# A change to a kernel

A Trainium2 kernel in raw Bass. Each change is traced through the code before it is run; then its result is given, and at the end why.

## The inputs

From the reference program:

~~~python
kernel_name = 'mk_conv_seq_d4_conv_nchw16_r4_045031'
~~~

The reference program's inputs, by name, type and shape:

~~~text
x: float32 [16, 16, 32, 32]
L0_conv_pn_g: float32 [1024]
L0_conv_pn_b: float32 [1024]
L0_conv_Wqk_p: float32 [1024, 2048]
L0_conv_Wv_p: float32 [1024, 1024]
L0_conv_conv_p_w: float32 [128, 1, 3, 3]
L0_conv_conv_p_b: float32 [128]
L0_conv_Wout_p: float32 [1024, 1024]
L0_conv_pln_g: float32 [1024]
L0_conv_pln_b: float32 [1024]
L0_conv_Wqk_w: float32 [1024, 2048]
L0_conv_wn_g: float32 [16384]
L0_conv_wn_b: float32 [16384]
L0_conv_Wv_w: float32 [16384, 1024]
L0_conv_conv_w_w: float32 [128, 1, 3, 3]
L0_conv_conv_w_b: float32 [128]
L0_conv_Wout_w: float32 [1024, 16384]
L1_conv_w1: float32 [16, 16, 3, 3]
L1_conv_b1: float32 [16]
L1_conv_w2: float32 [16, 16, 3, 3]
L1_conv_b2: float32 [16]
L2_conv_w1: float32 [16, 16, 3, 3]
L2_conv_b1: float32 [16]
L2_conv_w2: float32 [16, 16, 3, 3]
L2_conv_b2: float32 [16]
L3_conv_alpha_param: float32 []
L3_conv_beta_param: float32 []
~~~

## The kernel

This version passes the check below. Parts that the changes do not touch are left out, as marked.

~~~python
from contextlib import ExitStack
import concourse.bass as bass
from concourse import mybir
F32 = mybir.dt.float32
FR = mybir.dt.float32r
ALU = mybir.AluOpType
ACT = mybir.ActivationFunctionType
AX = mybir.AxisListType
P = 128
B, C, S = 16, 16, 32
HEADS = 8
PS = 8
PPW = S // PS
TOK = B * PPW * PPW
PD = PS * PS * C
WD = S * S * C
DH = PD // HEADS
KC = PD // P
TT = TOK // P
NBLK = TT * HEADS
BL = B // TT
G = 4
RG = S // G
WP = S + 2
ROWF = WP * B
ROW = S * B
NSLOT = 4
SLOTF = KC * 1024
PREFIX = ["q", "V0", "V1", "k", "V2", "V3", "V4", "v", "V5", "V6", "V7", "wq", "wk", "o"]
NV = WD // P // KC
NO = WD // 1024
V_FIRST = 8
STEPS = 10
NCH = 4
CC = C // NCH
HALF = ROW // 2
SLOTS = STEPS * NCH
LOOP_FROM = NCH + 3
LOOPS = (SLOTS + 1 - LOOP_FROM) // NCH
LOOP_END = LOOP_FROM + NCH * LOOPS
LN_EPS, D_EPS, DT = 1e-5, 1e-6, 0.01
LN2 = 0.6931471805599453
NCONV = 4
WB = 8
WAVES = S // WB
NPIECE = 4
QUAD = 32
def columns(w, layer):
    return (0 if w == 0 else WB * w - 1 - layer), (S if w == WAVES - 1 else WB * (w + 1) - 1 - layer)
def convs_after(s):
    if s == NO - 1:
        return [(WAVES - 1, layer) for layer in range(NCONV)]
    return [(w, s - G + 1 - G * w) for w in range(WAVES - 1) if 0 <= s - G + 1 - G * w < NCONV]
def halo_rows(eng, copy, shifts, w, layer, source, waits, halo_sem):
    a_, b_ = columns(w, layer)
    src, halo = source
    at = slice(a_ * B, b_ * B)
    cols = lambda part, g0, g1, dw: src[part, g0:g1, a_ + dw:b_ + dw, :].rearrange("p g w b -> p g (w b)")
    for semaphore, count in waits:
        eng.wait_ge(semaphore, count)
    for dw in shifts:
        copy(halo[dw * QUAD:(dw + 1) * QUAD, 1:G, at], cols(slice(P - QUAD, P), 0, G - 1, dw)).then_inc(halo_sem, 1)
    for n, dw in enumerate(shifts):
        eng.wait_ge(halo_sem, (w * NCONV + layer) * 2 * len(shifts) + n + 1)
        copy(halo[dw * QUAD:dw * QUAD + C, 0:G - 1, at], cols(slice(0, C), 1, G, dw)).then_inc(halo_sem, 1)
def pairs_done(w, layer, h):
    return (w * NCONV // 2 + layer // 2) * 2 + h + 1
PARAMS = [("pn_g", KC), ("pn_b", KC), ("pln_g", KC), ("pln_b", KC), ("wn_g", P), ("wn_b", P),
          ("cp_w", 9), ("cp_b", 1), ("cw_w", KC), ("cw_b", KC), ("conv_b", NCONV), ("alpha", 1), ("beta", 1),
          ("ident", P), ("mask", P), ("pool", P)]
COL, _at = {}, 0
for _n, _w in PARAMS:
    COL[_n] = (_at, _at + _w)
    _at += _w
NPARAM = _at
UX = ((1, "SV"), (-1, "-SV"))
UY = ((0, "2DV"), (1, "DV"), (-1, "DV"))
UXY = ((2, "DS"), (1, "2DS"), (-1, "-2DS"), (-2, "-DS"))
UYY = ((0, "6DD"), (1, "4DD"), (-1, "4DD"), (2, "DD"), (-2, "DD"))
UXX = ((0, "-2SS"), (2, "SS"), (-2, "SS"))
MATS = ["SV", "-SV", "DV", "2DV", "SS", "-2SS", "DS", "2DS", "-2DS", "-DS", "DD", "4DD", "6DD"]
NF = (S - 2) * B
EDGE_BANK = (3, 4, 0, 1)
NVM = 2 * len(MATS) * P
def build(nc, x_patch, x_window, x_conv, params, wqk_p, wv_p, wout_p, wqk_w, wv_w, wout_w,
          conv_band, conv_halo, vmats, edge, out):
    with ExitStack() as ctx:
        def sb(name, cols):
            return ctx.enter_context(nc.sbuf_tensor(name, [P, cols], F32))
        def sem(name):
            return ctx.enter_context(nc.semaphore(name))
        with ExitStack() as shared:
            vmr = shared.enter_context(nc.sbuf_tensor("vmr", [P, NVM], FR))
            u_parts = shared.enter_context(nc.sbuf_tensor("u_parts", [P, 2 * NCH * ROWF], FR))
        ring = sb("ring", NSLOT * SLOTF)
        prm = sb("prm", NPARAM)
# ... lines 97 to 100 left out
        reg_b = sb("reg_b", 2048)
# ... lines 102 to 107 left out
        bank = ctx.enter_context(nc.psum_tensor("bank", [P, 8, 512], F32))
        def par(name):
            a, b = COL[name]
            return prm[:, a:b]
# ... lines 112 to 128 left out
        at = [0]
        def sm(cols):
            at[0] += cols
            return small[:, at[0] - cols:at[0]]
        rstd_p, patch_part, patch_part2 = (reg_c[:, n * TOK:(n + 1) * TOK] for n in range(1, 4))
        wsum, wsq_sum, wrstd, pl_sum, pl_sq_sum, pl_rstd = (sm(B) for _ in range(6))
        pl = sm(KC * B)
        pl_sq = reg_f[:, 0:KC * B]
        pln = sm(KC * 2 * B)
        negmax, psum_exp, pinv = sm(NBLK), sm(NBLK), sm(NBLK)
        logit, lmax, wexp, wwt, omd, fct, line, ds, nds = (sm(2) for _ in range(9))
        eps_ln = sm(1)
        dst = sm(TOK // 4)
        wft = sm(KC * 2 * B)
        ld_patch, ld_prm, ld_win, ld_img = sem("ld_patch"), sem("ld_prm"), sem("ld_win"), sem("ld_img")
        ld_slot = [sem(f"ld_slot{r}") for r in range(NSLOT)]
        ld_band, ld_vm = sem("ld_band"), sem("ld_vm")
        pe = {n: sem("pe_" + n) for n in (
            "slot_used", "patch_mean", "patch_var", "win_mean", "pool", "win_var", "pl_mean", "pl_var", "qkv",
            "scores", "vt", "pt", "attn", "out", "ds", "conv", "fld1", "fld2", "edge", "chunk")}
        ve = {n: sem("ve_" + n) for n in (
            "order", "consts", "patch_part", "patch_centred", "fl", "win_sums", "win_centred", "win_sq_sums", "xw", "pl_sums",
            "pl_sq_sums", "pln", "negmax", "prob", "pf", "dsl", "stage", "conv", "bank_turn", "img",
            "clip1", "clip2", "num", "slope", "outer", "cross", "kh", "cliph", "diff", "clipd", "u", "pad", "fin", "halo", "u_in")}
        ac = {n: sem("ac_" + n) for n in (
            "order", "patch_sq", "patch_std", "fl", "win_sq", "win_std", "pl_std", "qkv", "vt", "exp", "pt", "rows",
            "wwk", "wv", "conv", "p2", "sqr", "lnw", "psq", "w15", "lnd", "inv", "beta", "x3", "hi", "halo", "u_in")}
        po = {n: sem("po_" + n) for n in ("zero", "stat", "bandz", "pick", "vm", "padz", "lo", "cxy", "m", "absum", "hn")}
        ld_last, st_out = [sem(f"ld_last{n}") for n in range(NPIECE)], sem("st_out")
        block = ctx.enter_context(nc.Block())
        stat = reg_e
        STATF = KC * B + B
        stat_v = [reg_e[:, 1024 + m * STATF:1024 + (m + 1) * STATF] for m in range(4)]
        CB = (RG + 2) * C
        bands = reg_c[:, 0:3 * NCONV * CB].rearrange("p (m n) -> p m n", n=CB)
        hmats = xw[:, 0:2 * NCONV * P].rearrange("p (m n) -> p m n", n=P)
        halo_of = {0: reg_e[:, :].rearrange("p (g n) -> p g n", g=G), 1: reg_f[:, :].rearrange("p (g n) -> p g n", g=G)}
        def halo_source(layer):
            return (xa4, halo_of[0]) if layer % 2 == 0 else (xb4, halo_of[1])
        def halo_waits(w, layer):
            if layer == 0:
                return [(ve["stage"], G * (w + 1)), (po["zero"], 4)]
            before = ve if layer % 2 == 0 else ac
            return [(before["conv"], pairs_done(w, layer - 1, 1))]
        la = [NVM + 2 * NCH * ROWF]
        def arena(cols):
            la[0] += cols
            return ring[:, la[0] - cols:la[0]]
        u = [reg_a[:, x * ROWF:(x + 1) * ROWF] for x in range(3)] + [reg_g[:, 0:ROWF]]
        u3 = lambda c: u[c].rearrange("p (w b) -> p w b", b=B)
        x3 = arena(NCH * ROW).rearrange("p (x n) -> p x n", x=NCH)
        edge_m = arena(P)
        dual = lambda cols: [arena(cols) for _ in range(2)]
        u_hi = [u_parts[:, c * ROWF:(c + 1) * ROWF] for c in range(NCH)]
        u_lo = [u_parts[:, (NCH + c) * ROWF:(NCH + c + 1) * ROWF] for c in range(NCH)]
        u_in = lambda c: u[c][:, B:(S + 1) * B]
        u_half = lambda c, half: u[c][:, B + half * HALF:B + (half + 1) * HALF]
        vm = ring[:, la[0]:la[0] + NVM]
        fld = dual(5 * NF)
        p2, cxy, mxy, slope = dual(NF), dual(NF), dual(NF), dual(NF)
        ab, abs_ = dual(2 * NF), dual(NF)
        num = dual(2 * NF)
        lnw, den = dual(NF), dual(2 * NF)
        kh = dual(2 * NF)
        hb, dif = ([reg_b[:, n * NF:(n + 1) * NF] for n in ns] for ns in ((0, 1), (2, 3)))
        assert la[0] <= NSLOT * SLOTF
        def bank_set(q):
            return 5 - 5 * q
        def fields_in(q, n, m=1):
            return bank[:, bank_set(q) + n:bank_set(q) + n + m, 0:NF]
        def mat(name, first):
            n = MATS.index(name) + (0 if first else len(MATS))
            return vmr[:, n * P:(n + 1) * P]
        def slot_ready(eng, k):
            eng.wait_ge(ld_slot[k % NSLOT], 16 * (k // NSLOT + 1))
        k0 = len(PREFIX)
        k1 = k0 + NV - V_FIRST
        U_PREFIX = V_FIRST + 2
        U_V = U_PREFIX + NV - V_FIRST
        U_ALL = U_V + NO
# ... lines 209 to 218 left out
        def _(sp):
            sp.dma_start(reg_a[:, :], x_patch).then_inc(ld_patch, 16)
            sp.dma_start(xw[:, 0:P * B], x_window).then_inc(ld_win, 16)
            vslot = 0
            for k, kind in enumerate(PREFIX + ["V"] * NSLOT):
                if k >= NSLOT:
                    sp.wait_ge(*released[k - NSLOT])
                if kind in ("q", "k"):
                    n0 = 0 if kind == "q" else PD
                    src = wqk_p.rearrange("(p k) n -> p k n", k=KC)[:, :, n0:n0 + PD]
                elif kind == "v":
                    src = wv_p.rearrange("(p k) n -> p k n", k=KC)
                elif kind == "o":
                    src = wout_p.rearrange("(h d) n -> d h n", d=DH)
                elif kind in ("wq", "wk"):
                    src = wqk_w[("wq", "wk").index(kind)].rearrange("p (k n) -> p k n", k=KC)
                else:
                    src = wv_w[vslot].rearrange("p (k n) -> p k n", k=KC)
                    vslot += 1
                sp.dma_start(slot[k % NSLOT], src).then_inc(ld_slot[k % NSLOT], 16)
            with sp.Fori(1, (NV - V_FIRST) // NSLOT) as i:
                for m in range(NSLOT):
                    sp.wait_ge(pe["slot_used"], i * NSLOT + (U_PREFIX + m - NSLOT + 1))
                    r = (k0 + m) % NSLOT
                    sp.dma_start(ring[:, r * SLOTF:(r + 1) * SLOTF], wv_w[i * NSLOT + (V_FIRST + m)]).then_inc(ld_slot[r], 16)
            with sp.Fori(0, NO // NSLOT - 1) as i:
                for m in range(NSLOT):
                    sp.wait_ge(pe["slot_used"], i * NSLOT + (U_V + m - NSLOT + 1))
                    r = (k1 + m) % NSLOT
                    sp.dma_start(ring[:, r * SLOTF:(r + 1) * SLOTF], wout_w[i * NSLOT + m]).then_inc(ld_slot[r], 16)
            for s_ in range(NO - NSLOT, NO):
                sp.wait_ge(pe["slot_used"], U_V + s_ - NSLOT + 1)
                r = (k1 + s_) % NSLOT
                if s_ < NO - 1:
                    sp.dma_start(ring[:, r * SLOTF:(r + 1) * SLOTF], wout_w[s_]).then_inc(ld_slot[r], 16)
            for n in range(NPIECE):
                sp.dma_start(ring[:, r * SLOTF + n * SLOTF // NPIECE:r * SLOTF + (n + 1) * SLOTF // NPIECE],
                             wout_w[NO - 1, :, n * SLOTF // NPIECE:(n + 1) * SLOTF // NPIECE]).then_inc(ld_last[n], 16)
            sp.wait_ge(pe["slot_used"], U_ALL)
            sp.dma_start(vm, vmats).then_inc(ld_vm, 16)
            sp.dma_start(edge_m, edge).then_inc(ld_vm, 16)
            for x in range(NCH):
                sp.wait_ge(ve["fin"], x + 1)
                sp.dma_start(out[x * P:(x + 1) * P, :], x3[:, x, :]).then_inc(st_out, 16)
            sp.wait_ge(st_out, 16 * NCH)
        @block.tensor
        def _(te):
            def used(ins):
                ins.then_inc(pe["slot_used"], 1)
            def all_sum(dst, src, ready, value, signal):
                te.wait_ge(ready, value)
                te.matmul(dst, ones[:, :], src, start=True, stop=True).then_inc(pe[signal], 1)
            def project_t(k, first, between=None):
                slot_ready(te, k)
# ... lines 273 to 286 left out
            def thin(k, lhs, b_, n0, start, stop, pieces=False):
                for c in range(KC):
                    if pieces and c % (KC // NPIECE) == 0:
                        te.wait_ge(ld_last[c // (KC // NPIECE)], 16)
                    for j in range(4):
                        ins = te.matmul(bank[32 * j:32 * j + 32, b_, n0:n0 + 256], lhs(c),
                                        slot[k % NSLOT][:, c, 256 * j:256 * j + 256],
                                        start=start and c == 0, stop=stop and c == KC - 1, skip_group_check=True)
                return ins
            def v_slot(s):
                k = PREFIX.index(f"V{s}")
                slot_ready(te, k)
                used(thin(k, lambda c: xw[:, (s * KC + c) * B:(s * KC + c) * B + 2 * B], 7, 0, s == 0, False))
# ... lines 300 to 306 left out
            def window_sums():
                te.wait_ge(ve["patch_centred"], 1)
                all_sum(bank[:, 0, 0:B], wsq_sum, ve["win_sq_sums"], 1, "win_var")
                all_sum(bank[:, 1, 0:B], pl_sum, ve["pl_sums"], 1, "pl_mean")
# ... lines 311 to 386 left out
            def conv(w, layer):
                a_, b_ = columns(w, layer)
                src, halo = halo_source(layer)
                out_ = lambda g: bank[:, g, 0:(b_ - a_) * B]
                for g in range(G):
                    if layer % 2:
                        te.wait_ge(ac["conv"], pairs_done(w, layer - 1, g // 2))
                    elif layer:
                        te.wait_ge(ve["conv"], pairs_done(w, layer - 1, g // 2))
                    elif w:
                        te.wait_ge(ve["conv"], pairs_done(w - 1, NCONV - 1, g // 2))
                    for dw in range(3):
                        te.matmul(out_(g), bands[:, layer * 3 + dw, C:C + P],
                                  src[:, g, a_ + dw:b_ + dw, :], start=(dw == 0), stop=False)
                te.wait_ge(ac["halo"], 2 * (w * NCONV + layer + 1))
                te.wait_ge(ve["halo"], 4 * (w * NCONV + layer + 1))
                for g in range(G):
                    te.matmul(out_(g), hmats[0:6 * C, layer + (NCONV if g == G - 1 else 0), :], halo[0:6 * C, g, a_ * B:b_ * B],
                              start=False, stop=True).then_inc(pe["conv"], 1)
            def chunk_rows(x, g, half):
                w0 = half * S // 2
                return te.matmul(bank[QUAD * g:QUAD * (g + 1), 4 + x, (1 - half) * HALF:(2 - half) * HALF],
                                 pick[:, x * QUAD:(x + 1) * QUAD],
                                 xa4[:, g, 1 + w0:1 + w0 + S // 2, :], start=True, stop=True, skip_group_check=True)
            for s_ in range(NO):
# ... lines 412 to 416 left out
                if s_ == NO - 1:
                    te.wait_ge(po["pick"], 1)
                    te.wait_ge(ve["conv"], pairs_done(WAVES - 2, NCONV - 1, 1))
                    for x in range(NCH):
                        te.wait_ge(ve["bank_turn"], NO + x + 1)
# ... lines 422 to 424 left out
                for w, layer in convs_after(s_):
# ... lines 426 to 429 left out
                    conv(w, layer)
            te.wait_ge(ac["u_in"], NCH)
            for h in range(2):
                te.wait_ge(ve["conv"], pairs_done(WAVES - 1, NCONV - 1, h))
                for x in range(NCH):
                    for g in (2 * h, 2 * h + 1):
                        ins = chunk_rows(x, g, 1)
                    if h:
                        ins.then_inc(pe["chunk"], 1)
            def stencil(dst, part, first, terms, high):
                p3 = part.rearrange("p (w b) -> p w b", b=B)
                for n, (off, m) in enumerate(terms):
                    last = te.matmul(dst[:, 0:NF], mat(m, first), p3[:, 2 + off:S + off, :],
                                     start=(high and n == 0), stop=(not high and n == len(terms) - 1))
                return last
            def fields(k, c, first, reuse):
                b1 = bank_set((c + 1) % 2)
                if first and c == 0:
                    te.wait_ge(ac["u_in"], NCH + 2)
                    te.wait_ge(ve["u_in"], 2)
                te.wait_ge(ac["hi"], k)
                if reuse:
                    te.wait_ge(ve["kh"], k - 2)
                for n, terms in enumerate((UX, UY, UXY)):
                    stencil(bank[:, b1 + n, :], u_hi[c], first, terms, True)
# ... lines 455 to 458 left out
                if reuse or c:
                    te.wait_ge(ve["clip2"], k - 1)
                for n, terms in enumerate((UYY, UXX)):
                    stencil(bank[:, 3 + n, :], u_hi[c], first, terms, True)
# ... lines 463 to 467 left out
                fields(c + 1, c, True, c >= 2)
            with te.Fori(1, STEPS) as i:
                for c in range(NCH):
                    fields(i * NCH + (c + 1), c, False, True)
            for x in range(NCH):
                if x < 2:
                    te.wait_ge(ve["clip2"], SLOTS)
                else:
                    te.wait_ge(ve["kh"], SLOTS - 1)
                te.wait_ge(ve["pad"], SLOTS - NCH + x + 1)
                te.matmul(bank[:, EDGE_BANK[x], :], edge_m, u_in(x), start=True, stop=True).then_inc(pe["edge"], 1)
        @block.vector
        def _(v):
            n_order = [0]
            def then(ins):
                n_order[0] += 1
                ins.then_inc(ve["order"], 1)
                v.wait_ge(ve["order"], n_order[0])
            def kb(row, k):
                return row.unsqueeze(1).to_broadcast([P, k, row.shape[1]])
# ... lines 488 to 498 left out
            then(v.tensor_scalar(mean, bank[:, 0, 0:TOK], 1.0 / PD, None, ALU.mult))
            v.tensor_tensor(fl, fl, kb(mean, KC), ALU.subtract).then_inc(ve["patch_centred"], 1)
            for w2 in range(2):
                ins = v.tensor_reduce(reg_g[:, w2 * 256:(w2 + 1) * 256],
# ... lines 503 to 518 left out
            v.wait_ge(pe["pool"], 1)
            v.tensor_tensor(xwk, xwk, kb(wsum, P), ALU.subtract).then_inc(ve["win_centred"], 1)
            for q in range(4):
                then(v.tensor_copy(pl[32 * q:32 * q + 32, :], bank[32 * q:32 * q + 32, 3, q * P:(q + 1) * P]))
# ... lines 523 to 536 left out
            then(v.tensor_tensor(xwk, xwk, par("wn_g").unsqueeze(2).to_broadcast([P, P, B]), ALU.mult))
            v.tensor_tensor(xwk, xwk, par("wn_b").unsqueeze(2).to_broadcast([P, P, B]), ALU.add).then_inc(ve["xw"], 1)
            v.wait_ge(ac["pl_std"], 1)
            then(v.reciprocal(pl_rstd, pl_rstd))
            then(v.tensor_tensor(pl3, pl3, kb(pl_rstd, KC), ALU.mult))
            then(v.tensor_tensor(pl3, pl3, par("pln_g").unsqueeze(2).to_broadcast([P, KC, B]), ALU.mult))
            v.tensor_tensor(pln.rearrange("p (k b) -> p k b", b=2 * B)[:, :, 0:B], pl3,
                            par("pln_b").unsqueeze(2).to_broadcast([P, KC, B]), ALU.add).then_inc(ve["pln"], 1)
            for n in range(4):
                v.wait_ge(pe["scores"], n + 1)
                if n == 0:
                    v.wait_ge(ac["qkv"], 12)
                then(v.scalar_tensor_tensor(prob[:, 4 * n:4 * n + 4, :],
                                            bank[:, n, :].rearrange("p (i k) -> p i k", k=P), DH ** -0.5,
                                            kb(par("mask"), 4), ALU.mult, ALU.add))
            v.tensor_reduce(negmax, prob, AX.X, ALU.max, negate=True).then_inc(ve["negmax"], 1)
            v.wait_ge(ac["vt"], 4)
            then(v.tensor_scalar(reg_g[:, :], reg_f[:, :], par("cp_w")[:, 4:5], par("cp_b"), ALU.mult, ALU.add))
# ... lines 555 to 588 left out
            v.wait_ge(pe["slot_used"], U_PREFIX)
            v.wait_ge(ac["wwk"], 1)
            qk = reg_b[:, 256:512]
            then(v.tensor_tensor(qk, bank[:, 6, 0:256], reg_b[:, 0:256], ALU.mult))
            then(v.tensor_reduce(logit, qk.rearrange("p (h d) -> p h d", h=2), AX.X, ALU.add))
            then(v.tensor_scalar(logit, logit, DH ** -0.5, None, ALU.mult))
            then(v.tensor_reduce(lmax, logit.unsqueeze(2), AX.X, ALU.max))
            v.tensor_tensor(logit, logit, lmax, ALU.subtract).then_inc(ve["dsl"], 1)
            v.wait_ge(ac["wwk"], 2)
            then(v.tensor_reduce(lmax, wexp.unsqueeze(2), AX.X, ALU.add))
            then(v.reciprocal(lmax, lmax))
# ... lines 600 to 609 left out
            then(v.tensor_scalar(reg_b[:, 0:64], ones[:, 0:64], ds[:, 0:1], None, ALU.mult))
            v.tensor_scalar(reg_b[:, 64:128], ones[:, 0:64], ds[:, 1:2], None, ALU.mult).then_inc(ve["dsl"], 1)
            v.wait_ge(pe["ds"], 1)
            for t in range(TT):
# ... lines 614 to 618 left out
            for t in range(TT):
# ... lines 620 to 623 left out
                v.tensor_tensor(xv, xv, tr.rearrange("p w (g b) -> p w g b", b=BL), ALU.add).then_inc(ve["img"], 1)
            v.wait_ge(ac["wv"], 1)
            wv_s, w0, t1, t2 = (reg_b[:, 256 * n:256 * n + 256] for n in range(4))
            for h in range(2):
# ... lines 628 to 635 left out
            v.tensor_tensor(wft, t1, t2, ALU.add).then_inc(ve["bank_turn"], NSLOT)
            def conv(w, layer):
                a_, b_ = columns(w, layer)
                for h in range(2):
                    v.wait_ge(pe["conv"], (w * NCONV + layer) * G + 2 * h + 2)
                    xv = xa4[:, 2 * h:2 * h + 2, 1 + a_:1 + b_, :]
                    v.scalar_tensor_tensor(
                        xv, bank[:, 2 * h:2 * h + 2, 0:(b_ - a_) * B].rearrange("p g (w b) -> p g w b", b=B),
                        par("conv_b")[:, layer:layer + 1], xv, ALU.add, ALU.add).then_inc(ve["conv"], 1)
            for s_ in range(NO):
                i, m = s_ // NSLOT, s_ % NSLOT
# ... lines 647 to 650 left out
                xv = xa4[:, m, 1 + WB * i:1 + WB * (i + 1), :]
                v.tensor_tensor(xv, xv, tr.rearrange("p (w b) -> p w b", b=2 * B)[:, :, 0:B],
                                ALU.add).then_inc(ve["stage"], 1)
                for w, layer in convs_after(s_):
                    halo_rows(v, v.tensor_copy, (1, 2), w, layer, halo_source(layer), halo_waits(w, layer), ve["halo"])
                    if layer % 2:
                        conv(w, layer)
            def f(par_, n, m=1):
                return fld[par_][:, n * NF:(n + m) * NF]
            def slot_step(k, q, c, new, old, end, first=False):
                n = 1 - q
                if old:
                    v.wait_ge(po["m"], k - 1)
                    v.tensor_tensor(num[n][:, 0:NF], mxy[n], fields_in(n, 2)[:, 0, :], ALU.subtract).then_inc(ve["num"], 1)
                if new:
                    v.wait_ge(pe["fld1"], k)
                    v.tensor_scalar(f(q, 0, 3).rearrange("p (x n) -> p x n", x=3), fields_in(q, 0, 3), 10.0, -10.0,
                                    ALU.min, ALU.max).then_inc(ve["clip1"], 1)
                if old:
                    v.wait_ge(ve["num"], k - 1)
                    v.wait_ge(po["hn"], k - 1)
                    v.wait_ge(ac["inv"], k - 1)
                    v.tensor_tensor(kh[n].rearrange("p (x n) -> p x n", x=2), num[n].rearrange("p (x n) -> p x n", x=2),
                                    fields_in(n, 0, 2), ALU.mult).then_inc(ve["kh"], 1)
                if new:
                    v.wait_ge(pe["fld2"], k)
                    v.tensor_scalar(f(q, 3, 2).rearrange("p (x n) -> p x n", x=2), bank[:, 3:5, 0:NF], 10.0, -10.0,
                                    ALU.min, ALU.max).then_inc(ve["clip2"], 1)
                    v.wait_ge(ac["sqr"], k)
                    v.scalar_tensor_tensor(slope[q], fields_in(q, 1)[:, 0, :], 1.0, p2[q],
                                           ALU.add, ALU.add).then_inc(ve["slope"], 1)
                    v.wait_ge(ve["clip2"], k)
                    v.scalar_tensor_tensor(ab[q].rearrange("p (x n) -> p x n", x=2), fields_in(q, 0, 2), 1.0,
                                           f(q, 3, 2).rearrange("p (x n) -> p x n", x=2),
                                           ALU.add, ALU.mult).then_inc(ve["outer"], 1)
                if end:
                    v.wait_ge(ac["beta"], k - 2)
                    v.scalar_tensor_tensor(dif[q], kh[q][:, 0:NF], par("alpha"), hb[q],
                                           ALU.mult, ALU.add).then_inc(ve["diff"], 1)
                if old:
                    v.wait_ge(ve["kh"], k - 1)
                    v.tensor_scalar(kh[n], kh[n], 5.0, -5.0, ALU.min, ALU.max).then_inc(ve["cliph"], 1)
                if end:
                    v.wait_ge(ve["diff"], k - 2)
                    v.tensor_scalar(dif[q], dif[q], 1.0, -1.0, ALU.min, ALU.max).then_inc(ve["clipd"], 1)
                if new:
                    v.wait_ge(po["cxy"], k)
                    v.scalar_tensor_tensor(cxy[q], cxy[q], -2.0, f(q, 2), ALU.mult, ALU.mult).then_inc(ve["cross"], 1)
                if end:
                    v.wait_ge(ve["clipd"], k - 2)
                    if first:
                        v.wait_ge(ac["x3"], k - 2)
                    inner = u[c][:, 2 * B:S * B]
                    v.scalar_tensor_tensor(inner, dif[q], DT, inner,
                                           ALU.mult, ALU.add).then_inc(ve["u"], 1)
                    v.wait_ge(ve["u"], k - 2)
                    v.tensor_copy(u3(c)[:, 1:S + 1:S - 1, :], u3(c)[:, 2:S:S - 3, :]).then_inc(ve["pad"], 1)
            for n in ("alpha", "beta"):
                then(v.scalar_tensor_tensor(par(n), par(n), -1.0, par(n), ALU.mult, ALU.max))
            for x in range(1, NCH, 2):
                v.wait_ge(pe["chunk"], NCH + x + 1)
                v.tensor_copy(u_half(x, 1), bank[:, 4 + x, 0:HALF]).then_inc(ve["u_in"], 1)
            finished = ((0,), (1,), (2, 3))
            for k in range(1, LOOP_FROM):
                slot_step(k, k % 2, (k - 3) % NCH, True, k > 1, k > 2, True)
            with v.Fori(1, LOOPS + 1) as i:
                for m in range(NCH):
                    slot_step(i * NCH + (m + 3), (m + 3) % 2, m, True, True, True)
            for k in range(LOOP_END, SLOTS + 3):
                slot_step(k, k % 2, (k - 3) % NCH, k <= SLOTS, k <= SLOTS + 1, True, False)
                for x in finished[k - SLOTS] if k >= SLOTS else ():
                    v.wait_ge(pe["edge"], x + 1)
                    v.wait_ge(ac["x3"], x + 1)
                    v.scalar_tensor_tensor(x3[:, x, :], bank[:, EDGE_BANK[x], :], 0.7, x3[:, x, :],
                                           ALU.mult, ALU.add).then_inc(ve["fin"], 1)
        @block.scalar
        def _(a):
            a.dma_start(prm[:, :], params).then_inc(ld_prm, 16)
            nc.scalar.preload_act_table_set("sqrt_and_others")
            a.wait_ge(ve["consts"], 1)
            a.wait_ge(ve["patch_centred"], 1)
            a.activation(reg_b[:, :], reg_a[:, :], ACT.Square).then_inc(ac["patch_sq"], 1)
            a.wait_ge(pe["patch_var"], 1)
            a.activation(rstd_p, bank[:, 1, 0:TOK], ACT.Sqrt, bias=eps_ln, scale=1.0 / PD).then_inc(ac["patch_std"], 1)
            a.wait_ge(ld_prm, 16)
            for c in range(KC):
                a.wait_ge(ve["fl"], c + 1)
                a.activation(fl[:, c, :], fl[:, c, :], ACT.Identity, bias=par("pn_b")[:, c:c + 1]).then_inc(ac["fl"], 1)
            a.wait_ge(ve["win_centred"], 1)
            a.activation(reg_g[:, :], xw[:, 0:P * B], ACT.Square).then_inc(ac["win_sq"], 1)
            for n in range(4):
                if n == 2:
                    a.wait_ge(pe["win_var"], 1)
                    a.activation(wrstd, bank[:, 0, 0:B], ACT.Sqrt, bias=eps_ln, scale=1.0 / WD).then_inc(ac["win_std"], 1)
                a.wait_ge(pe["qkv"], n + 1)
                a.activation(reg_c[:, n * 512:(n + 1) * 512], bank[:, 4 + n % 2, :], ACT.Copy).then_inc(ac["qkv"], 1)
            a.wait_ge(po["zero"], 1)
            a.dma_start(xa4[:, :, 1:S + 1, :], x_conv.rearrange("p (g w b) -> p g w b", g=G, b=B)).then_inc(ld_img, 16)
            for n in range(4):
                a.wait_ge(pe["qkv"], 4 + n + 1)
                a.activation(reg_d[:, n * 512:(n + 1) * 512], bank[:, 4 + n % 2, :], ACT.Copy).then_inc(ac["qkv"], 1)
            a.wait_ge(pe["pl_var"], 1)
            a.activation(pl_rstd, bank[:, 2, 0:B], ACT.Sqrt, bias=eps_ln, scale=1.0 / PD).then_inc(ac["pl_std"], 1)
            for n in range(4):
                a.wait_ge(pe["qkv"], 8 + n + 1)
                a.activation(reg_e[:, n * 512:(n + 1) * 512], bank[:, 4 + n % 2, :], ACT.Copy).then_inc(ac["qkv"], 1)
            for n in range(4):
                a.wait_ge(pe["vt"], n + 1)
                a.activation(reg_f[:, n * 512:(n + 1) * 512], bank[:, 4 + n % 2, :], ACT.Copy).then_inc(ac["vt"], 1)
            a.wait_ge(ve["negmax"], 1)
            for i in range(NBLK):
                a.activation(prob[:, i, :], prob[:, i, :], ACT.Exp, bias=negmax[:, i:i + 1],
                             accum_out=psum_exp[:, i:i + 1]).then_inc(ac["exp"], 1)
            for n in range(4):
                a.wait_ge(pe["pt"], n + 1)
                a.activation(reg_b[:, n * 512:(n + 1) * 512], bank[:, 4 + n % 2, :], ACT.Copy).then_inc(ac["pt"], 1)
            a.wait_ge(pe["slot_used"], U_PREFIX)
            a.activation(reg_b[:, 0:256], bank[:, 6, 256:512], ACT.Copy).then_inc(ac["wwk"], 1)
            a.wait_ge(ve["dsl"], 1)
            a.activation(wexp, logit, ACT.Exp).then_inc(ac["wwk"], 1)
            for n in range(4):
                a.wait_ge(pe["out"], n + 1)
                a.activation(reg_c[:, n * 512:(n + 1) * 512], bank[:, 4 + n % 2, :], ACT.Copy).then_inc(ac["rows"], 1)
            a.wait_ge(pe["slot_used"], U_V)
            a.wait_ge(ve["img"], TT)
            a.activation(reg_b[:, 0:256], bank[:, 7, 0:256], ACT.Copy).then_inc(ac["wv"], 1)
            nc.scalar.preload_act_table_set("natural_log_exp_and_others")
            for w, layer in [c for s_ in range(NO) for c in convs_after(s_)]:
                a_, b_ = columns(w, layer)
                halo_rows(a, lambda o, i: a.activation(o, i, ACT.Copy), (0,), w, layer, halo_source(layer),
                          halo_waits(w, layer), ac["halo"])
                if (w, layer) == (WAVES - 1, 0):
                    a.wait_ge(po["padz"], 2)
                    for x in range(NCH):
                        a.wait_ge(pe["chunk"], x + 1)
                        a.activation(u_half(x, 0), bank[:, 4 + x, HALF:2 * HALF], ACT.Copy).then_inc(ac["u_in"], 1)
                if layer % 2:
                    continue
                for h in range(2):
                    a.wait_ge(pe["conv"], (w * NCONV + layer) * G + 2 * h + 2)
                    a.activation(xb4[:, 2 * h:2 * h + 2, 1 + a_:1 + b_, :],
                                 bank[:, 2 * h:2 * h + 2, 0:(b_ - a_) * B].rearrange("p g (w b) -> p g w b", b=B),
                                 ACT.Relu, bias=par("conv_b")[:, layer:layer + 1]).then_inc(ac["conv"], 1)
            def u_there(c):
                a.wait_ge(ac["u_in"], NCH + c // 2 + 1)
                if c % 2:
                    a.wait_ge(ve["u_in"], c // 2 + 1)
            def high(k, c, later):
                if not later:
                    u_there(c)
                    a.activation(u_hi[c], u[c], ACT.Copy).then_inc(ac["hi"], 1)
                    return
                a.wait_ge(ve["pad"], k - NCH)
                a.wait_ge(pe["fld2"], k - NCH)
                a.activation(u_hi[c][:, B:(S + 1) * B], u_in(c), ACT.Copy).then_inc(ac["hi"], 1)
            def slot_step(k, q, new, end, c, first=False):
                if c is not None:
                    high(k + 1, c, not first or k >= NCH)
                if end:
                    a.wait_ge(ve["cliph"], k - 2)
                    a.activation(hb[q], kh[q][:, NF:2 * NF], ACT.Copy, scale=par("beta")).then_inc(ac["beta"], 1)
                if not new:
                    return
                a.wait_ge(ve["clip1"], k)
                a.activation(p2[q], fld[q][:, 0:NF], ACT.Square).then_inc(ac["p2"], 1)
                a.activation(fields_in(q, 0, 3), fld[q][:, 0:3 * NF].rearrange("p (x n) -> p x n", x=3),
                             ACT.Square).then_inc(ac["sqr"], 1)
                a.wait_ge(ve["slope"], k)
                a.activation(lnw[q], slope[q], ACT.Ln, bias=D_EPS).then_inc(ac["lnw"], 1)
                a.activation(den[q][:, 0:NF], slope[q], ACT.Square).then_inc(ac["psq"], 1)
                a.wait_ge(ac["lnw"], k)
                a.activation(den[q][:, NF:2 * NF], lnw[q], ACT.Exp, bias=LN2, scale=1.5).then_inc(ac["w15"], 1)
                a.wait_ge(ac["psq"], k)
                a.wait_ge(ac["w15"], k)
                a.activation(den[q], den[q], ACT.Ln, bias=D_EPS).then_inc(ac["lnd"], 1)
                a.wait_ge(ve["outer"], k)
                a.wait_ge(ac["lnd"], k)
                a.activation(fields_in(q, 0, 2), den[q].rearrange("p (x n) -> p x n", x=2), ACT.Exp,
                             scale=-1.0).then_inc(ac["inv"], 1)
                if first and k <= NCH:
                    a.activation(x3[:, k - 1, :], u_in(k - 1), ACT.Copy, scale=0.3).then_inc(ac["x3"], 1)
            for x in (0, 2):
                a.wait_ge(pe["chunk"], NCH + x + 1)
                a.activation(u_half(x, 1), bank[:, 4 + x, 0:HALF], ACT.Copy).then_inc(ac["u_in"], 1)
            high(1, 0, False)
            for k in range(1, LOOP_FROM):
                slot_step(k, k % 2, True, k > 2, k % NCH, True)
            with a.Fori(1, LOOPS + 1) as i:
                for m in range(NCH):
                    slot_step(i * NCH + (m + 3), (m + 3) % 2, True, True, (m + 3) % NCH)
            for k in range(LOOP_END, SLOTS + 3):
                slot_step(k, k % 2, k <= SLOTS, True, k % NCH if k < SLOTS else None)
        @block.gpsimd
        def _(p):
            p.memset(xa[:, :], 0.0).then_inc(po["zero"], 1)
            p.wait_ge(pe["scores"], 4)
            p.memset(reg_d[:, :], 0.0).then_inc(po["zero"], 1)
            p.wait_ge(pe["attn"], 4)
            p.wait_ge(ve["xw"], 1)
            for m in range(NSLOT):
                n = V_FIRST + m
                p.tensor_copy(stat_v[m], xw[:, n * KC * B:n * KC * B + STATF]).then_inc(po["stat"], 1)
# ... lines 853 to 877 left out
            p.memset(reg_a[:, :], 0.0).then_inc(po["padz"], 1)
            p.memset(reg_g[:, :], 0.0).then_inc(po["padz"], 1)
            p.wait_ge(ld_vm, 32)
            p.tensor_copy(vmr[:, :], vm).then_inc(po["vm"], 1)
            def low(k, c, later=True):
                p.wait_ge(ac["hi"], k)
                at = slice(B, (S + 1) * B) if later else slice(0, ROWF)
                p.tensor_tensor(u_lo[c][:, at], u[c][:, at], u_hi[c][:, at].bitcast(F32),
                                ALU.subtract).then_inc(po["lo"], 1)
            def slot_step(k, q, c, new, old, padded, later=True):
                n = 1 - q
                if old:
                    if padded:
                        p.wait_ge(ve["pad"], k - 3)
                    p.wait_ge(ve["cross"], k - 1)
                    p.tensor_tensor(abs_[n], ab[n][:, 0:NF], ab[n][:, NF:2 * NF], ALU.add).then_inc(po["absum"], 1)
                    p.wait_ge(po["absum"], k - 1)
                    p.tensor_tensor(num[n][:, NF:2 * NF], abs_[n], cxy[n], ALU.add).then_inc(po["hn"], 1)
                if c is not None:
                    low(k + 1, c, later)
                if new:
                    p.wait_ge(ve["clip1"], k)
                    p.tensor_tensor(cxy[q], fld[q][:, 0:NF], fld[q][:, NF:2 * NF], ALU.mult).then_inc(po["cxy"], 1)
                    p.wait_ge(ve["clip2"], k)
                    p.tensor_tensor(mxy[q], fld[q][:, 3 * NF:4 * NF], fld[q][:, 4 * NF:5 * NF], ALU.mult).then_inc(po["m"], 1)
            low(1, 0, False)
            for k in range(1, LOOP_FROM):
                slot_step(k, k % 2, k % NCH, True, k > 1, k > 3, k >= NCH)
            with p.Fori(1, LOOPS + 1) as i:
                for m in range(NCH):
                    slot_step(i * NCH + (m + 3), (m + 3) % 2, (m + 3) % NCH, True, True, True)
            for k in range(LOOP_END, SLOTS + 2):
                slot_step(k, k % 2, k % NCH if k < SLOTS else None, k <= SLOTS, True, True)
    return nc
def vertical_operators(np):
    sv = np.eye(S) * 2 + np.eye(S, k=1) + np.eye(S, k=-1)
    dv = np.eye(S, k=1) - np.eye(S, k=-1)
    edge = np.eye(S)
    edge[0], edge[S - 1] = edge[1], edge[S - 2]
    ops = {"SV": sv / 8, "DV": dv / 8, "SS": sv @ sv / 64, "DS": dv @ sv / 64, "DD": dv @ dv / 64}
    def op(name):
        factor = name[:-2]
        return {"": 1, "-": -1}.get(factor) or int(factor), ops[name[-2:]]
    four = lambda m: np.kron(m.T, np.eye(CC))
    mats = [four(op(n)[0] * op(n)[1]) for n in MATS] + [four(op(n)[0] * op(n)[1] @ edge) for n in MATS]
    return (np.concatenate(mats, 1).astype(np.float32), four(edge).astype(np.float32))
def kernel(**inputs):
# ... lines 925 to 948 left out
    cols = {
# ... lines 950 to 955 left out
        "conv_b": np.tile(conv_b.T, (RG, 1)),
# ... lines 957 to 966 left out
    for n in ("x_patch", "x_window", "x_conv", "params", "wqk_p", "wv_p", "wout_p", "wqk_w", "wv_w", "wout_w",
# ... lines 968 to 970 left out
        args.append(nc.dram_tensor(n, arrays[n].shape, F32, kind="ExternalInput").ap())
    args.append(nc.dram_tensor("out", (NCH * P, ROW), F32, kind="ExternalOutput").ap())
# ... lines 973 to 977 left out
~~~

## The check

Each version is built for the chip and then run in the instruction-level simulator with its race detector on. The run must end, and the outputs must be finite and agree with the reference within bounds. A version can fail by a data race, a semaphore race, a deadlock, NaN or inf, wrong values, a read of memory that it has not written, or a refusal by the build. The simulator fills memory that was never written with NaN and refuses most reads of bytes that still belong to an earlier tile.

## Change 1, to the kernel above

~~~diff
--- before.py
+++ after.py
@@ -139,6 +139,7 @@
         logit, lmax, wexp, wwt, omd, fct, line, ds, nds = (sm(2) for _ in range(9))
         eps_ln = sm(1)
         dst = sm(TOK // 4)
+        neg_ab, ten_ab, mid_ab = sm(2), sm(2), sm(1)
         wft = sm(KC * 2 * B)
         ld_patch, ld_prm, ld_win, ld_img = sem("ld_patch"), sem("ld_prm"), sem("ld_win"), sem("ld_img")
         ld_slot = [sem(f"ld_slot{r}") for r in range(NSLOT)]
@@ -149,10 +150,10 @@
         ve = {n: sem("ve_" + n) for n in (
             "order", "consts", "patch_part", "patch_centred", "fl", "win_sums", "win_centred", "win_sq_sums", "xw", "pl_sums",
             "pl_sq_sums", "pln", "negmax", "prob", "pf", "dsl", "stage", "conv", "bank_turn", "img",
-            "clip1", "clip2", "num", "slope", "outer", "cross", "kh", "cliph", "diff", "clipd", "u", "pad", "fin", "halo", "u_in")}
+            "clip1", "clipxy", "clip2", "num", "slope", "outer", "cross", "kh", "diff", "clipd", "u", "scales", "fin", "halo", "u_in")}
         ac = {n: sem("ac_" + n) for n in (
             "order", "patch_sq", "patch_std", "fl", "win_sq", "win_std", "pl_std", "qkv", "vt", "exp", "pt", "rows",
-            "wwk", "wv", "conv", "p2", "sqr", "lnw", "psq", "w15", "lnd", "inv", "beta", "x3", "hi", "halo", "u_in")}
+            "wwk", "wv", "conv", "p2", "sqr", "sqxy", "lnw", "psq", "w15", "lnd", "inv", "low_end", "ends", "x3", "pad", "hi", "halo", "u_in")}
         po = {n: sem("po_" + n) for n in ("zero", "stat", "bandz", "pick", "vm", "padz", "lo", "cxy", "m", "absum", "hn")}
         ld_last, st_out = [sem(f"ld_last{n}") for n in range(NPIECE)], sem("st_out")
         block = ctx.enter_context(nc.Block())
@@ -190,7 +191,8 @@
         num = dual(2 * NF)
         lnw, den = dual(NF), dual(2 * NF)
         kh = dual(2 * NF)
-        hb, dif = ([reg_b[:, n * NF:(n + 1) * NF] for n in ns] for ns in ((0, 1), (2, 3)))
+        up, ends = dual(2 * NF), dual(2 * NF)
+        dif = reg_b[:, 0:NF]
         assert la[0] <= NSLOT * SLOTF
         def bank_set(q):
             return 5 - 5 * q
@@ -474,7 +476,7 @@
                     te.wait_ge(ve["clip2"], SLOTS)
                 else:
                     te.wait_ge(ve["kh"], SLOTS - 1)
-                te.wait_ge(ve["pad"], SLOTS - NCH + x + 1)
+                te.wait_ge(ac["pad"], SLOTS - NCH + x + 1)
                 te.matmul(bank[:, EDGE_BANK[x], :], edge_m, u_in(x), start=True, stop=True).then_inc(pe["edge"], 1)
         @block.vector
         def _(v):
@@ -657,15 +659,14 @@
                         conv(w, layer)
             def f(par_, n, m=1):
                 return fld[par_][:, n * NF:(n + m) * NF]
-            def slot_step(k, q, c, new, old, end, first=False):
+            def slot_step(k, q, c, new, old, first=False):
                 n = 1 - q
-                if old:
-                    v.wait_ge(po["m"], k - 1)
-                    v.tensor_tensor(num[n][:, 0:NF], mxy[n], fields_in(n, 2)[:, 0, :], ALU.subtract).then_inc(ve["num"], 1)
                 if new:
                     v.wait_ge(pe["fld1"], k)
-                    v.tensor_scalar(f(q, 0, 3).rearrange("p (x n) -> p x n", x=3), fields_in(q, 0, 3), 10.0, -10.0,
+                    v.tensor_scalar(f(q, 0, 2).rearrange("p (x n) -> p x n", x=2), fields_in(q, 0, 2), 10.0, -10.0,
                                     ALU.min, ALU.max).then_inc(ve["clip1"], 1)
+                    v.tensor_scalar(fields_in(q, 2)[:, 0, :], fields_in(q, 2)[:, 0, :], 10.0, -10.0,
+                                    ALU.min, ALU.max).then_inc(ve["clipxy"], 1)
                 if old:
                     v.wait_ge(ve["num"], k - 1)
                     v.wait_ge(po["hn"], k - 1)
@@ -683,41 +684,45 @@
                     v.scalar_tensor_tensor(ab[q].rearrange("p (x n) -> p x n", x=2), fields_in(q, 0, 2), 1.0,
                                            f(q, 3, 2).rearrange("p (x n) -> p x n", x=2),
                                            ALU.add, ALU.mult).then_inc(ve["outer"], 1)
-                if end:
-                    v.wait_ge(ac["beta"], k - 2)
-                    v.scalar_tensor_tensor(dif[q], kh[q][:, 0:NF], par("alpha"), hb[q],
-                                           ALU.mult, ALU.add).then_inc(ve["diff"], 1)
+                    v.wait_ge(po["cxy"], k)
+                    v.wait_ge(ve["clipxy"], k)
+                    v.scalar_tensor_tensor(cxy[q], cxy[q], -2.0, fields_in(q, 2)[:, 0, :],
+                                           ALU.mult, ALU.mult).then_inc(ve["cross"], 1)
                 if old:
-                    v.wait_ge(ve["kh"], k - 1)
-                    v.tensor_scalar(kh[n], kh[n], 5.0, -5.0, ALU.min, ALU.max).then_inc(ve["cliph"], 1)
-                if end:
-                    v.wait_ge(ve["diff"], k - 2)
-                    v.tensor_scalar(dif[q], dif[q], 1.0, -1.0, ALU.min, ALU.max).then_inc(ve["clipd"], 1)
+                    v.wait_ge(ac["ends"], k - 1)
+                    v.scalar_tensor_tensor(dif, ends[n][:, 0:NF], mid_ab, ends[n][:, NF:2 * NF],
+                                           ALU.subtract, ALU.add).then_inc(ve["diff"], 1)
+                    v.wait_ge(ve["diff"], k - 1)
+                    v.tensor_scalar(dif, dif, 1.0, -1.0, ALU.min, ALU.max).then_inc(ve["clipd"], 1)
+                    v.wait_ge(ve["clipd"], k - 1)
+                    if first and k - 1 <= NCH:
+                        v.wait_ge(ac["x3"], k - 1)
+                    inner = u[c][:, 2 * B:S * B]
+                    v.scalar_tensor_tensor(inner, dif, -DT, inner,
+                                           ALU.mult, ALU.add).then_inc(ve["u"], 1)
                 if new:
-                    v.wait_ge(po["cxy"], k)
-                    v.scalar_tensor_tensor(cxy[q], cxy[q], -2.0, f(q, 2), ALU.mult, ALU.mult).then_inc(ve["cross"], 1)
-                if end:
-                    v.wait_ge(ve["clipd"], k - 2)
-                    if first:
-                        v.wait_ge(ac["x3"], k - 2)
-                    inner = u[c][:, 2 * B:S * B]
-                    v.scalar_tensor_tensor(inner, dif[q], DT, inner,
-                                           ALU.mult, ALU.add).then_inc(ve["u"], 1)
-                    v.wait_ge(ve["u"], k - 2)
-                    v.tensor_copy(u3(c)[:, 1:S + 1:S - 1, :], u3(c)[:, 2:S:S - 3, :]).then_inc(ve["pad"], 1)
+                    v.wait_ge(po["m"], k)
+                    v.wait_ge(ac["sqxy"], k)
+                    v.tensor_tensor(num[q][:, 0:NF], mxy[q], fields_in(q, 2)[:, 0, :], ALU.subtract).then_inc(ve["num"], 1)
             for n in ("alpha", "beta"):
                 then(v.scalar_tensor_tensor(par(n), par(n), -1.0, par(n), ALU.mult, ALU.max))
+            both = prm[:, COL["alpha"][0]:COL["beta"][1]]
+            then(v.tensor_scalar(neg_ab, both, -1.0, None, ALU.mult))
+            then(v.tensor_scalar(ten_ab, both, 10.0, None, ALU.mult))
+            then(v.tensor_tensor(mid_ab, par("alpha"), par("beta"), ALU.add))
+            v.tensor_scalar(mid_ab, mid_ab, 5.0, None, ALU.mult).then_inc(ve["scales"], 1)
             for x in range(1, NCH, 2):
                 v.wait_ge(pe["chunk"], NCH + x + 1)
                 v.tensor_copy(u_half(x, 1), bank[:, 4 + x, 0:HALF]).then_inc(ve["u_in"], 1)
-            finished = ((0,), (1,), (2, 3))
+            v.wait_ge(ve["scales"], 1)
+            finished = ((0, 1), (2, 3))
             for k in range(1, LOOP_FROM):
-                slot_step(k, k % 2, (k - 3) % NCH, True, k > 1, k > 2, True)
+                slot_step(k, k % 2, (k - 2) % NCH, True, k > 1, True)
             with v.Fori(1, LOOPS + 1) as i:
                 for m in range(NCH):
-                    slot_step(i * NCH + (m + 3), (m + 3) % 2, m, True, True, True)
-            for k in range(LOOP_END, SLOTS + 3):
-                slot_step(k, k % 2, (k - 3) % NCH, k <= SLOTS, k <= SLOTS + 1, True, False)
+                    slot_step(i * NCH + (m + 3), (m + 3) % 2, (m + 1) % NCH, True, True)
+            for k in range(LOOP_END, SLOTS + 2):
+                slot_step(k, k % 2, (k - 2) % NCH, k <= SLOTS, True)
                 for x in finished[k - SLOTS] if k >= SLOTS else ():
                     v.wait_ge(pe["edge"], x + 1)
                     v.wait_ge(ac["x3"], x + 1)
@@ -795,29 +800,41 @@
                 a.wait_ge(ac["u_in"], NCH + c // 2 + 1)
                 if c % 2:
                     a.wait_ge(ve["u_in"], c // 2 + 1)
+            def pad(k, c):
+                a.wait_ge(ve["u"], k)
+                a.activation(u3(c)[:, 1:S + 1:S - 1, :], u3(c)[:, 2:S:S - 3, :], ACT.Copy).then_inc(ac["pad"], 1)
             def high(k, c, later):
                 if not later:
                     u_there(c)
                     a.activation(u_hi[c], u[c], ACT.Copy).then_inc(ac["hi"], 1)
                     return
-                a.wait_ge(ve["pad"], k - NCH)
+                pad(k - NCH, c)
+                a.wait_ge(ac["pad"], k - NCH)
                 a.wait_ge(pe["fld2"], k - NCH)
                 a.activation(u_hi[c][:, B:(S + 1) * B], u_in(c), ACT.Copy).then_inc(ac["hi"], 1)
-            def slot_step(k, q, new, end, c, first=False):
+            def slot_step(k, q, new, old, c, first=False):
+                n = 1 - q
                 if c is not None:
                     high(k + 1, c, not first or k >= NCH)
-                if end:
-                    a.wait_ge(ve["cliph"], k - 2)
-                    a.activation(hb[q], kh[q][:, NF:2 * NF], ACT.Copy, scale=par("beta")).then_inc(ac["beta"], 1)
+                if new:
+                    a.wait_ge(ve["clip1"], k)
+                    a.activation(p2[q], fld[q][:, 0:NF], ACT.Square).then_inc(ac["p2"], 1)
+                    a.activation(fields_in(q, 0, 2), fld[q][:, 0:2 * NF].rearrange("p (x n) -> p x n", x=2),
+                                 ACT.Square).then_inc(ac["sqr"], 1)
+                if old:
+                    a.wait_ge(ve["kh"], k - 1)
+                    a.activation(up[n], kh[n], ACT.Relu, bias=5.0).then_inc(ac["low_end"], 1)
+                    a.wait_ge(ac["low_end"], k - 1)
+                    a.activation(ends[n][:, 0:NF], up[n][:, 0:NF], ACT.Relu, bias=ten_ab[:, 0:1], scale=neg_ab[:, 0:1])
+                    a.activation(ends[n][:, NF:2 * NF], up[n][:, NF:2 * NF], ACT.Relu, bias=ten_ab[:, 1:2],
+                                 scale=neg_ab[:, 1:2]).then_inc(ac["ends"], 1)
                 if not new:
                     return
-                a.wait_ge(ve["clip1"], k)
-                a.activation(p2[q], fld[q][:, 0:NF], ACT.Square).then_inc(ac["p2"], 1)
-                a.activation(fields_in(q, 0, 3), fld[q][:, 0:3 * NF].rearrange("p (x n) -> p x n", x=3),
-                             ACT.Square).then_inc(ac["sqr"], 1)
                 a.wait_ge(ve["slope"], k)
                 a.activation(lnw[q], slope[q], ACT.Ln, bias=D_EPS).then_inc(ac["lnw"], 1)
                 a.activation(den[q][:, 0:NF], slope[q], ACT.Square).then_inc(ac["psq"], 1)
+                a.wait_ge(ve["cross"], k)
+                a.activation(fields_in(q, 2)[:, 0, :], fields_in(q, 2)[:, 0, :], ACT.Square).then_inc(ac["sqxy"], 1)
                 a.wait_ge(ac["lnw"], k)
                 a.activation(den[q][:, NF:2 * NF], lnw[q], ACT.Exp, bias=LN2, scale=1.5).then_inc(ac["w15"], 1)
                 a.wait_ge(ac["psq"], k)
@@ -833,13 +850,17 @@
                 a.wait_ge(pe["chunk"], NCH + x + 1)
                 a.activation(u_half(x, 1), bank[:, 4 + x, 0:HALF], ACT.Copy).then_inc(ac["u_in"], 1)
             high(1, 0, False)
+            a.wait_ge(ve["scales"], 1)
             for k in range(1, LOOP_FROM):
-                slot_step(k, k % 2, True, k > 2, k % NCH, True)
+                slot_step(k, k % 2, True, k > 1, k % NCH, True)
             with a.Fori(1, LOOPS + 1) as i:
                 for m in range(NCH):
                     slot_step(i * NCH + (m + 3), (m + 3) % 2, True, True, (m + 3) % NCH)
-            for k in range(LOOP_END, SLOTS + 3):
+            for k in range(LOOP_END, SLOTS + 2):
                 slot_step(k, k % 2, k <= SLOTS, True, k % NCH if k < SLOTS else None)
+                for n in range(SLOTS - 3, SLOTS + 1):
+                    if k == max(n + 1, SLOTS - 1):
+                        pad(n, (n - 1) % NCH)
         @block.gpsimd
         def _(p):
             p.memset(xa[:, :], 0.0).then_inc(po["zero"], 1)
@@ -884,11 +905,11 @@
                 at = slice(B, (S + 1) * B) if later else slice(0, ROWF)
                 p.tensor_tensor(u_lo[c][:, at], u[c][:, at], u_hi[c][:, at].bitcast(F32),
                                 ALU.subtract).then_inc(po["lo"], 1)
-            def slot_step(k, q, c, new, old, padded, later=True):
+            def slot_step(k, q, c, new, old, after, later=True):
                 n = 1 - q
                 if old:
-                    if padded:
-                        p.wait_ge(ve["pad"], k - 3)
+                    if after:
+                        p.wait_ge(ve["u"], k - 2)
                     p.wait_ge(ve["cross"], k - 1)
                     p.tensor_tensor(abs_[n], ab[n][:, 0:NF], ab[n][:, NF:2 * NF], ALU.add).then_inc(po["absum"], 1)
                     p.wait_ge(po["absum"], k - 1)
@@ -902,7 +923,7 @@
                     p.tensor_tensor(mxy[q], fld[q][:, 3 * NF:4 * NF], fld[q][:, 4 * NF:5 * NF], ALU.mult).then_inc(po["m"], 1)
             low(1, 0, False)
             for k in range(1, LOOP_FROM):
-                slot_step(k, k % 2, k % NCH, True, k > 1, k > 3, k >= NCH)
+                slot_step(k, k % 2, k % NCH, True, k > 1, k > 2, k >= NCH)
             with p.Fori(1, LOOPS + 1) as i:
                 for m in range(NCH):
                     slot_step(i * NCH + (m + 3), (m + 3) % 2, (m + 3) % NCH, True, True, True)
~~~

### Trace

1. The diff, in order.
- `sm`: `neg_ab`, `ten_ab` (2 columns each) and `mid_ab` (1), placed before `wft`.
- Semaphores: `ve` loses `cliph`, `pad`, gains `clipxy`, `scales`; `ac` loses `beta`, gains `sqxy`, `low_end`, `ends`, `pad`.
- Arena: `up`, `ends` are `dual(2 * NF)`; `dif` becomes one buffer, `reg_b[:, 0:NF]`.
- Tensor: the edge matmul waits on `ac["pad"]`.
- Vector: `clip1` covers two fields; uxy is clipped in place in PSUM; `num` moves to the end of step k; the `u` update moves one step earlier; `finished` has two groups.
- Scalar: takes the column padding, `up`, `ends` and `sqxy`.
- GpSimd: waits on `ve["u"]` at k-2 instead of `ve["pad"]` at k-3.

2. Space. NF = 480, ROWF = 544, NVM = 3328. The arena begins at 7680; x3 gives 9728, edge_m 9856, fld 14656, four duals 18496, ab 20416, abs_ 21376, num 23296, lnw 24256, den 26176, kh 28096, up 30016, ends 31936. The limit is 4*8192 = 32768, so the assert holds. The `small` columns go from 867 to 872; its width is in a left-out line and is not guessed at. Semaphores grow by three, to 111, below the 256 on the core, of which some are reserved.

3. Is the arithmetic the same? `up` = relu(kh+5). `ends` = relu(10a - a*up) = a*(5 - clip(kh)), since a is made nonnegative by the `ALU.max` line. `dif` = ends0 - 5(a+b) + ends1 = -(a*c0 + b*c1). It is clipped symmetrically and applied with `-DT`. The result is the old update, up to rounding of about 5e-7 before the factor 0.01. `alpha` and `beta` are adjacent in PARAMS, so `both` is exactly two columns.

4. New constants. Each `then` waits before the next read, the last multiply increments `scales`, and both Vector and Scalar wait for it before their loops. Scale and bias as [P,1] operands are legal for ACTIVATE. `bias=5.0` is a float of the same form as `bias=D_EPS`. Relu is in every table set according to the Trainium skill's ScalarE page, so the log/exp set still serves.

5. The uxy bank. At k=1 it is bank 2, at k=2 bank 7. `clipxy` runs after `fld1` k, while Scalar's `sqr` may run on banks 0 and 1 only. `cross` waits `po["cxy"]` and `clipxy`; `sqxy` waits `cross` k; `num` waits `sqxy` k and `po["m"]` k. So three uses of one bank by two engines are strictly ordered. The PSUM page warns of same-bank collisions even for reads; `inv` k on banks 0 and 1 beside `num` k on bank 2 is disjoint. In PSUM, slope and outer see only fields 0 and 1.

6. Does the tensor engine overwrite this bank early? `fields` waits `ve["kh"]` at k-2, and `kh` is issued after `wait_ge(ve["num"], ...)` for the same slot. The wait therefore still covers `num`, `sqxy` and `cross`.

7. Deadlock in a middle step, k=10. Scalar: high(11) does pad(7), needing u 7 from Vector step 8; then clip1 10, kh 9, slope 10, cross 10, outer 10. Vector: clip1, clipxy, kh 9 (needs inv 9 and hn 9), clip2, slope, outer, cross (needs cxy 10), diff (ends 9), u 9, num (m 10, sqxy 10). GpSimd: hn 9 needs u 8 and cross 9, both from step 9; lo 11 needs hi 11. Every wait points backward, and no cycle forms.

8. First trips. At k=2 Vector updates c=0 as u 1, after x3 1. At k=3 GpSimd first waits u 1. At k=4 Scalar does high(5) with pad(1, 0), and u 1 came in step 2. At k=6 Vector handles u 5 with no x3 wait needed, since x3 ends at 4. The loop uses (m+1)%4, which is (k-2)%4 for k = 4i+m+3.

9. Single `dif`: can diff k-1 overwrite what u k-2 still reads? The route is u k-2, then GpSimd's wait, then hn k-1, then Vector's wait before kh k-1, then diff k-1. The changed GpSimd wait closes this explicitly. Older users of reg_b finished before the stencil phase on waits of the earlier phases, wwk, wv and Vector's own `then` among them.

10. `ends` first half has no increment of its own. The semaphore is on the second ACTIVATE; the Trainium skill's TensorE page gives ScalarE as strict FIFO. That speaks of the queue rather than completion in so many words, but Vector's `slope` likewise reads `p2` on the strength of `sqr` alone, in unchanged code that passes the race detector. This is the weakest of the synchronisations. For reuse, ends k+1 waits kh k+1, issued by Vector after its clipd wait for the earlier diff; up and kh are covered by the ends wait.

11. `u` columns. Pad reads columns 2 and 31 and writes 1 and 32 after `ve["u"]`, and high waits `ac["pad"]` before copying. `low` waits `hi`, so it sees the padding. The next Vector write of the same c comes after `fld1` and cxy, which follow `lo`. u_hi reuse retains the `fld2` wait. mxy reuse is ordered by num k-2 and clip2 k.

12. Last trips. LOOPS = 8, LOOP_END = 39. Scalar step 39 does pad 36 in high(40), then pads 37 and 38 at its end; u 38 comes in Vector step 39 and needs ends 38. Step 40 does pad 39, step 41 pad 40. Edge 0 and 1 wait pads 37 and 38 and clip2 40, and write banks 3 and 4. Vector reads them at the end of step 40. Edge 2 waits kh 39 and pad 39, both from before Vector's edge waits. Edge 3 waits pad 40, from u 40 in Vector step 41, ahead of its group (2, 3). GpSimd ends at 41 with hn 40. Counts match at 40.

13. Weighing. No race, cycle or wrong term is found. The riskiest new access is the single `dif`, closed by `p.wait_ge(ve["u"], k - 2)` feeding hn; next is the uninstrumented half of `ends`. Residual doubt lies in the unseen width of `small` and the float bias 5.0. The forecast is a pass.

Verdict before the run: it passes the check (chance of passing: 80 in 100).

### Result

The version passed the check. It also gave the right result on a Trainium2 chip.

## Why change 1 passed

A near version deadlocked:

~~~text
DeadlockException: Deadlock detected!
simulate(): machine quiescent with 9 timeline(s) still parked — deadlock:
  The program has branches, so an instruction said to be still to come may never run.
  Core 0: PE is stuck at I-2253 (Matmult, kernel.py:480): ac_pad (Sem191) is 39 and must be >= 40. Everything found on this core that adds to it has run; ACT I-3573 (Activation, kernel.py:805) is the last in program order.
  Core 0: DVE is stuck at I-3018 (EventSemaphore, just before kernel.py:729): pe_edge (Sem128) is 3 and must be >= 4. PE I-2253 (Matmult, kernel.py:480) would add 1, but PE is stuck at it.
[cut]
~~~

From that version to this one:

~~~diff
--- before.py
+++ after.py
@@ -859,8 +859,7 @@
             for k in range(LOOP_END, SLOTS + 2):
                 slot_step(k, k % 2, k <= SLOTS, True, k % NCH if k < SLOTS else None)
-                if k > SLOTS - 2:
-                    pad(k - 1, (k - 2) % NCH)
-                if k == SLOTS - 2:
-                    pad(SLOTS - 3, 0)
+                for n in range(SLOTS - 3, SLOTS + 1):
+                    if k == max(n + 1, SLOTS - 1):
+                        pad(n, (n - 1) % NCH)
         @block.gpsimd
         def _(p):
~~~

The pass depends most on the last column pads. LOOPS is 8 and LOOP_END is 39, so Scalar's tail runs k = 39, 40, 41. Inside `high`, `pad(k - NCH, c)` supplies pads 1 to 36, the last in `high(40)`. Pads 37 to 40 must come from the tail. `for n in range(SLOTS - 3, SLOTS + 1)` with `k == max(n + 1, SLOTS - 1)` gives 37 and 38 at k = 39, 39 at k = 40, and 40 at k = 41, which makes 40 increments. Each needs `ve["u"]` n, issued by Vector in step n + 1, so no wait points forward.

The near version put `pad(SLOTS - 3, 0)` under `k == SLOTS - 2`, which is 38. The tail never takes that value, so only pads 38, 39 and 40 followed the 36. The message agrees: ac_pad is 39 and must be >= 40, everything that adds to it has run, and Vector waits for pe_edge 4, which that matmul would raise. By the code, edges 0 to 2 also had their counts met by later pads, with component 0's outer columns left stale.

The rule is from the code and the message: the increments issued must reach `SLOTS - NCH + x + 1` for x = 3. The chip run of the passing version gave the right result.

The trace in hindsight. The forecast was right. Step 12 decided it: it ran k = 39, 40 and 41 and placed pads 36 to 40 by number, ending at 40. Step 5 is false in "three uses of one bank by two engines": there are four, `clipxy`, `cross`, `sqxy` and `num`, all ordered as that step says. The recounted arena total of 31936 against 32768 and the `small` growth from 867 to 872 stand. The pass settles the left-out width of `small` (steps 2 and 13), the float `bias=5.0`, and, for this run, the un-incremented half of `ends` in step 10, which had leaned partly on unchanged code passing.

To carry over. When per-slot work moves into a function called only for later slots, list the tail iterations that really exist and count the increments up to the largest value any engine waits for; a special case tied to an index before the tail's start never runs.
